# A change to a kernel

A Trainium2 kernel in raw Bass. Each change is traced through the code before it is run; then its result is given, and at the end why.

## The inputs

From the reference program:

~~~python
kernel_name = 'mk_adaln_d2_jaxref_r8_89d2e4'
~~~

The reference program's inputs, by name, type and shape:

~~~text
L0_attn_inputs: float32 [1, 2048, 128]
L0_attn_WQ: float32 [128, 128]
L0_attn_WK: float32 [128, 128]
L0_attn_WV: float32 [128, 128]
L0_ffn_Wr: float32 [128, 16]
L0_ffn_br: float32 [16]
L0_ffn_W1: float32 [16, 128, 512]
L0_ffn_b1: float32 [16, 512]
L0_ffn_W2: float32 [16, 512, 128]
L0_ffn_b2: float32 [16, 128]
L0_c: float32 [1, 128]
L0_wmod: float32 [128, 768]
L1_attn_W_qkvb: float32 [3088, 128]
L1_attn_W_o: float32 [128, 1024]
L1_attn_ln_g: float32 [128]
L1_attn_ln_b: float32 [128]
L1_ffn_gate_w: float32 [128, 16]
L1_ffn_gate_b: float32 [16]
L1_ffn_w1: float32 [16, 128, 176]
L1_ffn_b1: float32 [16, 176]
L1_ffn_w3: float32 [16, 128, 176]
L1_ffn_b3: float32 [16, 176]
L1_ffn_w2: float32 [16, 176, 128]
L1_ffn_b2: float32 [16, 128]
L1_ffn_sw1: float32 [128, 352]
L1_ffn_sb1: float32 [352]
L1_ffn_sw3: float32 [128, 352]
L1_ffn_sb3: float32 [352]
L1_ffn_sw2: float32 [352, 128]
L1_ffn_sb2: float32 [128]
L1_c: float32 [1, 128]
L1_wmod: float32 [128, 768]
~~~

## The kernel

This version passes the check below. Parts that the changes do not touch are left out, as marked.

~~~python
import functools
from contextlib import ExitStack
import concourse.bass as bass
from concourse import mybir
ALU = mybir.AluOpType
ACT = mybir.ActivationFunctionType
AX_X = mybir.AxisListType.X
F32 = mybir.dt.float32
BF16 = mybir.dt.bfloat16
I32 = mybir.dt.int32
U32 = mybir.dt.uint32
P = 128
EPS = 1e-5
def after(eng, sem, n):
    if isinstance(n, int) and n <= 0:
        return
    eng.wait_ge(sem, n)
# ... lines 18 to 40 left out
def run_slots(eng, n, ring, work, look_up=None):
    deepest = max(lag for lag, _ in work)
    entries = [None] * n
    for s in range(n + deepest):
        for lag, stage in work:
            t = s - lag
            if not 0 <= t < n:
                continue
            if stage is None:
                entries[t] = look_up(t, 1)[0]
            else:
                stage(t, t % ring, t // ring, entries[t])
def build(nc, x, WQ, WK, WV, Wr0, br0, W1, b1, W2, b2, c01, wmod0, wmod1,
          WqkvbT, WoT, ln_g, ln_b, Wr1, br1, w1, b1e, w3, b3e, w2, b2e,
          sw1, sb1, sw3, sb3, sw2, sb2, out):
    T, D = x.shape
    NT = T // P
# ... lines 58 to 60 left out
    H1 = w1.shape[2]
    K1 = H1 // 2
# ... lines 63 to 70 left out
    TOPK = 2
    NX = 16
    SLOTS = TOPK * T // P + E - 1
    REGION = T + P
    SPARE = SLOTS - TOPK * T // P
    DUMMY = E * REGION
    ROWS = DUMMY + SPARE * P
    RW = D + 2
    NOWHERE = 1 << 20
    assert D == P and T % (2 * P) == 0 and SLOTS <= P
    xs = [nc.dram_tensor(f"sorted_tokens_{l}", [ROWS, RW], F32, kind="Internal").ap() for l in range(2)]
    ys = [nc.dram_tensor(f"results_{l}", [TOPK * T, D], F32, kind="Internal").ap() for l in range(2)]
    with ExitStack() as ctx:
        def sb(name, shape, dt=F32):
            return ctx.enter_context(nc.sbuf_tensor(name, shape, dt))
        def sem(name):
            return ctx.enter_context(nc.semaphore(name))
        bank = ctx.enter_context(nc.psum_tensor("bank", [P, 8, 512], F32))
        xres = sb("xres", [P, NT * D])
# ... lines 90 to 93 left out
        o13, o2, ob = 0, 2 * E * H1, 2 * E * H1 + 2 * E * D
        w13s = big[:, o13:o13 + 2 * E * H1]
        w2s = big[0:K1, o2:o2 + 2 * E * D]
        bias_big = sb("bias_big", [P, E * H0])
        b2B = sb("b2B", [P, E * D])
        Wa = sb("Wa", [P, 3, D])
        late = sb("late", [P, 4 * HD + NH + 2 * D])
        Wqkvb = late[:, 0:3 * HD + NH]
        Wo = late[:, 3 * HD + NH:4 * HD + NH].rearrange("p (c d) -> p c d", c=HD // P)
        lnB = late[:, 4 * HD + NH:4 * HD + NH + 2 * D].rearrange("p (k d) -> p k d", k=2)
        rows0 = late[:, 0:NT * TOPK * RW].rearrange("p (t k w) -> p t k w", t=NT, k=TOPK)
        Wr = sb("Wr", [P, 2, E])
        brB = sb("brB", [P, 2, E])
        sw13 = sb("sw13", [P, 2, HS])
        sw2s = sb("sw2s", [P, len(SC), D])
        sb13 = sb("sb13", [P, 2, len(SC)])
        cT = sb("cT", [P, 2])
        ident = sb("ident", [P, P])
        band = sb("band", [P, WIN])
        before = sb("before", [P, P], BF16)
        ones = sb("ones", [P, P], BF16)
        zeros = sb("zeros", [P, RW])
        result_row = sb("result_row", [P, NT, TOPK], I32)
        expert_id = sb("expert_id", [P, E])
        region_at = sb("region_at", [P, E])
        upto = sb("upto", [E, E])
        slot_id = sb("slot_id", [P, 1])
        eps = sb("eps", [P, 1])
        sc = sb("sc", [P, 6, 2])
        mcol = sb("mcol", [P, 2, 4])
        gB = sb("gB", [P, 2, 2, D])
        gates = sb("gates", [P, NT, TOPK])
        lnG = sb("lnG", [P, 2, D])
        hblk = sb("hblk", [P, PADT // (2 * BAND)])
        hwin = sb("hwin", [P, 2, NT])
        htot = sb("htot", [P, 1])
        st6 = sb("st6", [P, 3, 4])
        rows_all = sb("rows", [P, 4 * TOPK * RW])
        rows = rows_all[:, :].rearrange("p (b k w) -> p b k w", b=4, k=TOPK)
        macc = sb("macc", [P, 2, 2, E], BF16)
        slot_vals = sb("slot_vals", [P, 2])
        tbl = sb("tbl", [1, 2 * P], I32)
        counts = sb("counts", [1, E], I32)
        tiles_per = sb("tiles_per", [E, P])
        tiles_int = sb("tiles_int", [E, 2, P], I32)
        cumt = sb("cumt", [P, 3, E])
        sl = sb("sl", [P, 3])
        sums = sb("sums", [P, 6, NH])
        qk_sums = sb("qk_sums", [P, 2, NH])
        eb = sb("eb", [P, 4, NH])
        work = sb("work", [P, 7168])
        wmod = work[:, 4352:4352 + 12 * D].rearrange("p (l n) -> p l n", l=2)
        kT = work[:, 0:PADT]
        VW = D + 1
        V = work[:, PADT:PADT + (NT + 1) * VW].rearrange("p (t w) -> p t w", w=VW)
        siluB = work[:, 5888:5888 + 2 * P].rearrange("p (l n) -> p l n", l=2)
# ... lines 150 to 164 left out
        y_all = big[:, 0:2 * NT * D]
        ya = [big[:, ob + 8 * D + D * b:ob + 8 * D + D * (b + 1)] for b in range(4)]
        xg = [work[:, RW * b:RW * b + RW] for b in range(NX)]
        yo = [work[:, 4736 + D * b:4736 + D * b + D] for b in range(NX)]
        yb = [work[:, 6784 + D * b:6784 + D * b + D] for b in range(2)]
# ... lines 170 to 172 left out
        act1 = [work[:, 4384 + 176 * b:4384 + 176 * b + H1] for b in range(2)]
# ... lines 174 to 212 left out
        def ln_scale(dve, n, src, t, b):
            dve.wait_ge(n["rstd"], 2 * t + 2)
            dve.tensor_scalar(n["xn"][b], src, n["mv"][:, b, 0:1], n["r"][:, b, 1:2],
                              ALU.subtract, ALU.mult).then_inc(n["normed"], 1)
        PICK, RANK, GATE = 10, 4, 4
        def router(layer, ln, scale_shift, logits_ps, rank_ps, xT_ps):
            n = f"router{layer}_"
            return {
                "layer": layer, "ln": ln, "ss": scale_shift,
# ... lines 222 to 233 left out
                "sel": sb(n + "sel", [P, 2, 2, 2, E]),
                "pf": sb(n + "pf", [P, 2, 4]),
                "at": sb(n + "at", [P, NT // 2 if layer == 0 else 2, 4], I32),
# ... lines 237 to 243 left out
                "gated": sem(n + "gated"),
                "doubled": sem(n + "doubled") if layer else None,
# ... lines 246 to 259 left out
        def pe_logits(pe, r, t, b):
            pe.wait_ge(r["h"], t + 1)
            pe.matmul(r["logits_ps"][:, b % 2, :], r["hb"][:, b % 2, :], Wr[:, r["layer"], :],
                      start=True, stop=True).then_inc(r["logits"], 1)
        def pick_parts(dve, r):
            def add_bias(t, h, g, k):
                dve.wait_ge(r["logits"], t + 1)
                dve.tensor_tensor(r["lg"][:, h, :, :], r["logits_ps"],
                                  brB[:, r["layer"], :].unsqueeze(1).to_broadcast([P, 2, E]),
                                  ALU.add).then_inc(r["picked"], 1)
# ... lines 270 to 285 left out
            def as_float(t, h, g, k):
                dve.wait_ge(r["picked"], k + 5)
                dve.tensor_scalar(r["tf"][:, h, :, :], r["ti"][:, h, :, 0:2], 1.0, None, ALU.mult
# ... lines 289 to 295 left out
            def both(t, h, g, k):
                dve.wait_ge(r["picked"], k + 9)
                after(dve, r["rank"], g - 1)
                dve.tensor_tensor(r["pick"][:, h, :, :], r["hot"][:, h, :, 0, :], r["hot"][:, h, :, 1, :],
                                  ALU.add).then_inc(r["picked"], 1)
# ... lines 301 to 306 left out
        def act_exps(act, r, t, b, q):
# ... lines 308 to 311 left out
            after(act, r["gated"], GATE * (g - 1))
            act.activation(r["ex"][:, h, :], r["dx"][:, h, :], ACT.Exp).then_inc(r["exps"], 1)
        def pe_rank(pe, r, t, b, q):
# ... lines 315 to 319 left out
            for i in range(2):
                o = r["rank_ps"][:, i, :]
                pe.matmul(o, before[:, :], r["pick"][:, h, i, :], start=True, stop=False)
                if i:
                    pe.matmul(o, ones[:, :], r["pick"][:, h, 0, :], start=False, stop=False)
                pe.matmul(o, ones[:, :], macc[:, r["layer"], 0, :], start=False, stop=False)
                last = pe.matmul(o, ones[:, :], macc[:, r["layer"], 1, :], start=False, stop=True)
            last.then_inc(r["rank"], 1)
        def place_parts(dve, r):
            def by_expert(t, h, g, k):
                dve.wait_ge(r["rank"], g + 1)
                dve.tensor_tensor(r["rk"][:, h, :, :], r["rank_ps"],
                                  region_at[:, :].unsqueeze(1).to_broadcast([P, 2, E]),
                                  ALU.add).then_inc(r["placed"], 1)
                dve.tensor_tensor(macc[:, r["layer"], :, :], macc[:, r["layer"], :, :], r["pick"][:, h, :, :],
                                  ALU.add).then_inc(r["placed"], 1)
            def chosen(t, h, g, k):
                dve.wait_ge(r["placed"], k + 1)
                dve.tensor_tensor(r["sel"][:, h, :, :, :], r["hot"][:, h, :, :, :],
                                  r["rk"][:, h, :, :].unsqueeze(2).to_broadcast([P, 2, 2, E]),
                                  ALU.mult).then_inc(r["placed"], 1)
                dve.wait_ge(r["exps"], g + 1)
                dve.reduce_sum(r["se"][:, h, 0, :], r["ex"][:, h, 0:2 * E].rearrange("p (i e) -> p i e", i=2),
                               AX_X).then_inc(r["gated"], 1)
            def summed(t, h, g, k):
                dve.wait_ge(r["placed"], k + 3)
                dve.reduce_sum(r["pf"][:, h, :], r["sel"][:, h, :, :, :].rearrange("p i k e -> p (i k) e"),
                               AX_X).then_inc(r["placed"], 1)
                dve.wait_ge(r["gated"], GATE * g + 1)
                dve.reciprocal(r["se"][:, h, 1, :], r["se"][:, h, 0, :]).then_inc(r["gated"], 1)
            def stored(t, h, g, k):
                if r["layer"] == 1 and t >= 4:
                    dve.wait_ge(r["sent"][h], 16 * (t - 1 - 2 * h))
                dve.wait_ge(r["placed"], k + 4)
                dve.tensor_scalar(r["at"][:, g if r["layer"] == 0 else h, :], r["pf"][:, h, :], 1.0, None, ALU.mult
                                  ).then_inc(r["gated"], 1)
                dve.wait_ge(r["gated"], GATE * g + 2)
                at = rows0[:, t - 1:t + 1, :, D + 1] if r["layer"] == 0 else gates[:, t - 1:t + 1, :]
                dve.tensor_tensor(at,
                                  r["ex"][:, h, 2 * E:2 * E + 4].rearrange("p (i k) -> p i k", i=2),
                                  r["se"][:, h, 1, :].unsqueeze(2).to_broadcast([P, 2, 2]),
                                  ALU.mult).then_inc(r["gated"], 1)
            return [of_group(part, RANK) for part in (by_expert, chosen, summed, stored)]
        def pool_double(pool, r, t, b):
            pool.wait_ge(r["ln"]["normed"], t + 1)
            settle(pool, passed)
            pool.tensor_copy(rows[:, b, 1, 0:D], rows[:, b, 0, 0:D]).then_inc(r["doubled"], 1)
            pool.tensor_copy(rows[:, b, :, D:D + 1].rearrange("p k a -> p (k a)").bitcast(I32),
                             result_row[:, bass.ds(t, 1), :].rearrange("p a k -> p (a k)")).then_inc(r["doubled"], 1)
        own = {2: [rows0[:, t, 0, 0:D] for t in range(NT)], 5: [rows[:, b, 0, 0:D] for b in range(4)]}
        ln2, ln3, ln4, ln5 = (layer_norm(f"ln{k}", own.get(k)) for k in range(2, 6))
        stats1 = sb("ln1_all_stats", [P, NT, 6])
        mv1, r1 = sb("ln1_all_mv", [P, NT, 2]), sb("ln1_all_r", [P, 2, NT])
        small = [bank[:, 6, 2 * E * i:2 * E * (i + 1)].rearrange("p (i e) -> p i e", i=2) for i in range(2)]
        small[1] = bank[:, 7, 0:2 * E].rearrange("p (i e) -> p i e", i=2)
        router0 = router(0, ln2, (mcol[:, 0, 2:3], mcol[:, 0, 3:4]), *small,
                         bank[:, 5, 0:P])
        small1 = [bank[:, 7, 3 * P + 2 * E * i:3 * P + 2 * E * (i + 1)].rearrange("p (i e) -> p i e", i=2)
                  for i in range(2)]
        router1 = router(1, ln5, (mcol[:, 1, 2:3], mcol[:, 1, 3:4]), *small1,
                         bank[:, 7, 2 * P:3 * P])
        turned1, beta = bank[:, 7, 0:P], bank[:, 7, P:P + NH]
        attn1 = bank[:, 6, 0:P]
        ends = (0, 7)
        routers = [router0, router1]
# ... lines 385 to 398 left out
        e_x = [sem(f"e_x{b}") for b in range(NX)]
        e_y = [sem(f"e_y{b}") for b in range(NX)]
        e_yb = sem("e_biased_result")
        e_xT, e_xTc, e_h, e_hb, e_hT, e_hTc, e_o, e_yo = (
            sem("e_xT"), sem("e_xTc"), sem("e_hidden"), sem("e_hb"), sem("e_hT"), sem("e_hTc"),
            sem("e_out"), sem("e_yo"))
# ... lines 405 to 415 left out
        g_first = sem("g_first_added")
        g_x, g_st = sem("g_x"), sem("g_stored")
        g_g = e_x[:NT // 2]
        w2_scaled = sem("w2_scaled")
        def zero_rows(eng, engine, l, first, count):
            eng.wait_ge(t_counted, l + 1)
            for a in range(first, first + count, 8):
                n = table(engine, counts, 0, T)(a, 8)
                for i in range(8):
                    eng.dma_start(xs[l][bass.ds(n[i] + (a + i) * REGION, P), :], zeros[:, :]).then_inc(z_sent, 16)
        def table(engine, entries, at, top):
            def look_up(t, count):
                _, values = nc.values_load_multi_w_load_instructions(
                    entries[0:1, bass.ds(t + at, count)], engines=[engine], min_val=0, max_val=top,
                    skip_runtime_bounds_check_because="experts are made with a minimum against E - 1, rows and "
                                                      "counts come from the counts of at most T tokens")
                return values
            return look_up
        def uses(b):
            return len(range(b, SLOTS, NX))
        def moved(l, t):
            return 16 * (l * uses(t % NX) + t // NX)
        def all_row(ap, n):
            return ap.rearrange("(a n) -> a n", a=1).to_broadcast([P, n])
        def xt(t):
            return xres[:, bass.ds(t * D, D)]
        block = ctx.enter_context(nc.Block())
        @block.sync
        def _(sp):
            sp.dma_start(cT[:, :], c01).then_inc(ld_silu, 16)
            for g in range(NT // 4):
                sp.dma_start(xres[:, 4 * g * D:4 * (g + 1) * D].rearrange("p (t d) -> p t d", d=D),
# ... lines 448 to 458 left out
            for e in range(E):
                sp.wait_ge(b_x, e * NT // E + 1)
                sp.dma_start(bias_big[:, e * H0:(e + 1) * H0], all_row(b1[e, :], H0)).then_inc(ld_w0, 16)
                sp.dma_start(b2B[:, e * D:(e + 1) * D], all_row(b2[e, :], D)).then_inc(ld_w0, 16)
# ... lines 463 to 475 left out
            for l in range(2):
# ... lines 477 to 482 left out
                def load(t, b, q, row):
                    if l or t >= NX:
                        after(sp, e_xT, l * SLOTS + t - NX + 1)
# ... lines 486 to 488 left out
                    sp.dma_start(xg[b], xs[l][bass.ds(row, P), :]).then_inc(e_x[b], 16)
                rows_written()
                run_slots(sp, SLOTS, NX, [(0, None), (0, load)], table(mybir.EngineType.SP, tbl, 0, ROWS - P))
                if l == 0:
                    load_layer1()
                for b in range(NX):
                    sp.wait_ge(e_y[b], 16 * (l + 1) * uses(b))
                def weights1(t, b, q):
                    e = bass.ds(t, 1)
                    w13v = w13s.rearrange("p (e k h) -> p e k h", e=E, k=2)
                    bv = bias_big[:, 0:2 * E * H1].rearrange("p (e k h) -> p e k h", e=E, k=2)
                    for k, (w, bias) in enumerate(((w1, b1e), (w3, b3e))):
                        sp.dma_start(w13v[:, e, k, :], w[e, :, :].rearrange("e d h -> d e h")).then_inc(ld_w1, 16)
                        sp.dma_start(bv[:, e, k, :], bias[e, :].rearrange("(a e) h -> a e h", a=1)
                                     .to_broadcast([P, 1, H1])).then_inc(ld_w1, 16)
                    sp.dma_start(w2s.rearrange("p (e c d) -> p e c d", e=E, c=2)[:, e, :, :],
                                 w2[e, :, :].rearrange("e (c p) d -> p e c d", p=K1)).then_inc(ld_w1, 16)
                    sp.dma_start(b2B[:, :].rearrange("p (e d) -> p e d", e=E)[:, e, :],
                                 b2e[e, :].rearrange("(a e) d -> a e d", a=1).to_broadcast([P, 1, D])).then_inc(ld_w1, 16)
                def results(t, b, q):
                    if b % 2:
                        return
                    if not (isinstance(t, int) and t < 4):
                        sp.wait_ge(d_x, 2 * (t - 2))
                        settle(sp, passed)
                    sp.dma_start(big[:, ob + 2 * D * b:ob + 2 * D * (b + 2)].rearrange("p (a e) -> p a e", a=2),
                                 pair_rows(0, t)).then_inc(d_g[b // 2], 16)
                def pair_rows(l, t):
                    return (ys[l].rearrange("(n k) d -> n (k d)", k=TOPK)[bass.ds(t * P, 2 * P), :]
                            .rearrange("(a p) e -> p a e", a=2))
                if l == 0:
                    sp.wait_ge(e_o, SLOTS)
                    sp.wait_ge(e_yo, SLOTS)
                    run_tiles(sp, NT, 4, [(0, results), (2, weights1)])
                else:
                    for h in range(NT // 2):
                        sp.dma_start(y_all[:, 4 * D * h:4 * D * (h + 1)].rearrange("p (a e) -> p a e", a=2),
                                     pair_rows(1, 2 * h)).then_inc(g_g[h], 16)
                    for h in range(NT // 2):
                        sp.wait_ge(g_x, 2 * h + 2)
                        sp.dma_start(out[2 * h * P:2 * (h + 1) * P, :].rearrange("(a p) d -> p a d", a=2),
                                     xres[:, 2 * h * D:2 * (h + 1) * D].rearrange("p (a d) -> p a d", a=2)
                                     ).then_inc(g_st, 16)
            sp.wait_ge(g_st, 16 * (NT // 2))
        @block.gpsimd
        def _(pool):
            pool.memset(zeros[:, :], 0.0)
            pool.memset(eps[:, :], EPS)
            pool.memset(ones[:, :], 1.0)
            pool.memset(macc[:, :, :, :], 0.0)
            pool.memset(hT[:, 0:BAND], 0.0)
            pool.memset(hT[:, BAND + T:PADT], 0.0)
            pool.memset(kT[:, 0:BAND], 0.0)
            pool.memset(kT[:, BAND + T:PADT], 0.0)
            pool.memset(rows_all[:, :], 0.0)
            pool.iota(result_row[:, :, :], [[TOPK * P, NT], [1, TOPK]], base=0, channel_multiplier=TOPK)
            pool.memset(ident[:, :], 0.0)
            pool.memset(band[:, :], 1.0)
            pool.memset(before[:, :], 1.0)
            pool.memset(upto[:, :], 1.0)
            pool.iota(expert_id[:, :], [[1, E]], base=0, channel_multiplier=0, allow_small_or_imprecise_dtypes=True)
            pool.iota(region_at[:, :], [[REGION, E]], base=0, channel_multiplier=0, allow_small_or_imprecise_dtypes=True)
            pool.iota(slot_id[:, :], [[0, 1]], base=0, channel_multiplier=1,
                      allow_small_or_imprecise_dtypes=True).then_inc(s_consts, 1)
            pool.wait_ge(s_consts, 1)
# ... lines 554 to 572 left out
            pool.tensor_copy(rows0[:, :, :, D:D + 1].rearrange("p t k a -> p (t k a)").bitcast(I32),
# ... lines 574 to 580 left out
            def send0(t, b, q):
# ... lines 582 to 585 left out
                pool.wait_ge(router0["gated"], GATE * (g + 1))
                for i in range(2):
                    for k in range(TOPK):
                        c = 2 * i + k
                        pool.indirect_dma_start(xs[0], bass.IndirectOffsetOnAxis(router0["at"][:, g, c:c + 1], 0),
                                                rows0[:, t - 1 + i, k, :], None).then_inc(router0["sent"][b // 2], 16)
            pool.wait_ge(a_tail, TAILS)
            run_unrolled(NT, 4, [(0, send0)])
            def scatter_results(l):
                def stage(t, b, q, e):
                    pool.wait_ge(e_yo, l * SLOTS + t + 1)
                    pool.indirect_dma_start(ys[l], bass.IndirectOffsetOnAxis(xg[b][:, D:D + 1].bitcast(I32), 0),
                                            yo[b], None,
                                            bounds_check=TOPK * T - 1, oob_is_err=False).then_inc(e_y[b], 16)
                return stage
            run_slots(pool, SLOTS, NX, [(0, scatter_results(0))])
            def add_results(t, b, q):
                pool.wait_ge(d_g[b // 2], 16 * (q + 1))
                for k in range(TOPK):
                    after(pool, d_x, 2 * t + k)
                    pool.tensor_tensor(xt(t), xt(t), yg[b][:, k * D:(k + 1) * D], ALU.add).then_inc(d_x, 1)
            def product(t, b, q):
                pool.wait_ge(d_f, 2 * t + 2)
                f = ef[b % 2]
                pool.tensor_tensor(rf[b % 2][:, 0:HD], f[:, 0:HD], f[:, HD:2 * HD], ALU.mult).then_inc(d_qk, 1)
            def residual(t, b, q):
                pool.wait_ge(ln4["normed"], t + 1)
                pool.tensor_tensor(ya[b], ln4["xn"][b], lnG[:, 0, :], ALU.mult).then_inc(d_y, 1)
                pool.wait_ge(d_y, 3 * t + 1)
                pool.tensor_tensor(ya[b], ya[b], lnG[:, 1, :], ALU.add).then_inc(d_y, 1)
                pool.wait_ge(d_y, 3 * t + 2)
                pool.tensor_tensor(xt(t), xt(t), ya[b], ALU.add).then_inc(d_y, 1)
            def double1(t, b, q):
                pool_double(pool, router1, t, b)
            def send1(i):
                def stage(t, b, q):
                    if b % 2 == 0:
                        return
                    h, g = b // 2, 2 * q + b // 2
                    pool.wait_ge(router1["gated"], GATE * g + 3)
                    pool.wait_ge(router1["doubled"], 2 * (t + i) if i else 2 * t)
                    for k in range(TOPK):
                        c = 2 * i + k
                        pool.indirect_dma_start(xs[1], bass.IndirectOffsetOnAxis(router1["at"][:, h, c:c + 1], 0),
                                                rows[:, b - 1 + i, k, :], None).then_inc(router1["sent"][h], 16)
                return stage
            run_unrolled(NT, 4, [
                (10, double1), (8, residual), (6, product), (11, send1(1)), (11, send1(0)), (1, add_results)])
            pool.wait_ge(ld_w1, 96 * E)
            w = w2s.rearrange("p (e d) -> p e d", d=D)
            pool.tensor_tensor(w, w, gB[0:K1, 1, 1, :].unsqueeze(1).to_broadcast([K1, 2 * E, D]),
                               ALU.mult).then_inc(w2_scaled, 1)
            run_slots(pool, SLOTS, NX, [(0, scatter_results(1))])
        @block.scalar
        def _(act):
            act.dma_start(wmod[:, 0, :], wmod0).then_inc(ld_c, 16)
            act.preload_act_table_set("natural_log_exp_and_others")
            for k, w in ((1, WK), (2, WV)):
                act.dma_start(Wa[:, k, :], w).then_inc(ld_attn, 16)
            act.wait_ge(ld_silu, 16)
            act.activation(sc[:, 0, :], cT[:, :], ACT.Exp, scale=-1.0).then_inc(s_silu_act, 1)
            act.dma_start(wmod[:, 1, :], wmod1).then_inc(ld_c1, 16)
            act.dma_start(Wa[:, 0, :], WQ).then_inc(ld_attn, 16)
            act.wait_ge(s_consts, 3)
# ... lines 650 to 697 left out
            def tokens(l, scale_shift):
                def stage(t, b, q, e):
                    act.wait_ge(e_xT, l * SLOTS + t + 1)
                    after(act, e_h, l * SLOTS + t - 1)
# ... lines 702 to 709 left out
            run_slots(act, SLOTS, NX, [(0, tokens(0, router0["ss"])), (2, relu)])
# ... lines 711 to 740 left out
            def keep(t, b, q):
                act.wait_ge(router1["h"], t + 1)
                act.copy(hT[:, bass.ds(t * P, P)], router1["hb"][:, b % 2, :]).then_inc(f_in, 1)
            def modulate1(t, b, q):
                act_modulate(act, router1, t, b)
            def exps1(t, b, q):
                act_exps(act, router1, t, b, q)
# ... lines 748 to 764 left out
            def silu(t, b, q, e):
                act.wait_ge(e_hb, SLOTS + t + 1)
                act.wait_ge(e_hT, SLOTS + t - 1)
                act.activation(act1[b % 2], hb[b % 2][:, 0:H1], ACT.Silu).then_inc(e_silu, 1)
            def act_turned(t, b, q, e):
                act.wait_ge(e_hT, SLOTS + t + 1)
                act.wait_ge(e_o, SLOTS + t - 1)
                act.copy(hbT[b % 2][0:K1, 0:2 * P], bank[0:K1, 3 + b % 2, 0:2 * P]).then_inc(e_hTc, 1)
            run_slots(act, SLOTS, NX, [(2, silu), (0, tokens(1, router1["ss"])), (3, act_turned)])
        @block.vector
        def _(dve):
# ... lines 776 to 781 left out
            link(dve.tensor_scalar(sc[:, 1, :], sc[:, 0, :], 1.0, None, ALU.add))
            link(dve.reciprocal(sc[:, 2, :], sc[:, 1, :]))
            link(dve.tensor_tensor(sc[:, 3, :], sc[:, 2, :], cT[:, :], ALU.mult))
            dve.tensor_copy(siluB[:, :, :], sc[:, 3, :].unsqueeze(2).to_broadcast([P, 2, P])).then_inc(s_mod_used, 1)
            def stats(g):
                dve.wait_ge(ld_x[g], 16)
                settle(dve, passed)
                for t in range(4 * g, 4 * g + 4):
                    dve.bn_stats(stats1[:, t, :], xt(t)).then_inc(a_st, 1)
# ... lines 791 to 795 left out
            def columns(l):
                cols = bank[:, 7, 4 * l:4 * l + 4].rearrange("p (k i) -> p k i", k=2)
                mcols = mcol[:, l, :].rearrange("p (k i) -> p k i", k=2)
                dve.tensor_scalar(mcols[:, :, 0], cols[:, :, 0], 1.0, None, ALU.mult).then_inc(s_mod_ready, 1)
                dve.tensor_scalar(mcols[:, :, 1], cols[:, :, 1], 1.0, None, ALU.add).then_inc(s_mod_ready, 1)
            def gate_vectors():
                g = bank[:, 6, :].rearrange("p (c n) -> p c n", c=4)
                link(dve.tensor_scalar(gtmp[:, 0, :, :], g, -1.0, None, ALU.mult))
                link(dve.tensor_tensor(gtmp[:, 1, :, :], gtmp[:, 0, :, :], g, ALU.max))
                link(dve.tensor_scalar(gtmp[:, 0, :, :], gtmp[:, 1, :, :], 0.25, None, ALU.max))
                link(dve.tensor_scalar(gtmp[:, 2, :, :], g, 0.0, 2.0, ALU.is_ge, ALU.mult))
                link(dve.scalar_tensor_tensor(gB[:, :, :, :].rearrange("p l k n -> p (l k) n"), gtmp[:, 2, :, :], -1.0,
                                              gtmp[:, 0, :, :], ALU.add, ALU.mult))
            def values(g):
                dve.wait_ge(a_vp, g + 1)
                dve.tensor_tensor(V[:, 4 * g:4 * (g + 1), 0:D],
                                  bank[:, 4 + g % 2, :].rearrange("p (i n) -> p i n", i=4),
                                  gB[:, 0, 0, :].unsqueeze(1).to_broadcast([P, 4, D]), ALU.mult).then_inc(a_v, 1)
            def scaled(g):
                dve.wait_ge(a_rstd, 2 * g + 2)
                after(dve, a_xT, g - 1)
                for t in range(4 * g, 4 * g + 4):
                    dve.tensor_scalar(xn1[:, t % 8, :], xt(t), mv1[:, t, 0:1], r1[:, 1, t:t + 1],
                                      ALU.subtract, ALU.mult).then_inc(a_n, 1)
# ... lines 820 to 836 left out
            def block_sums(g):
                n = 8 + (g == NT // 4 - 1)
                dve.wait_ge(a_h, g + 1)
                dve.reduce_sum(hblk[:, 8 * g:8 * g + n],
# ... lines 841 to 849 left out
            dve.reduce_sum(htot[:, :], hblk[:, :], AX_X).then_inc(a_hs, 1)
            even = hblk[:, 0:2 * NT].rearrange("p (t k) -> p t k", k=2)
            dve.tensor_tensor(hwin[:, 0, :], even[:, :, 0], even[:, :, 1], ALU.add).then_inc(a_hs, 1)
            dve.wait_ge(a_hs, NT // 4 + 2)
            dve.scalar_tensor_tensor(hwin[:, 1, :], hwin[:, 0, :], htot[:, :],
                                     hblk[:, 1:2 * NT + 1].rearrange("p (t k) -> p t k", k=2)[:, :, 1],
                                     ALU.subtract, ALU.add).then_inc(a_hs, 1)
            values(NT // 4 - 1)
            dve.wait_ge(a_vp, NT // 4 + 1)
            dve.tensor_tensor(V[0:2 * BAND, NT, 0:D], bank[0:2 * BAND, 4, 0:D],
                              gB[0:2 * BAND, 0, 0, :], ALU.mult).then_inc(a_v, 1)
            dve.wait_ge(s_consts, 3)
            def outside_rows(half):
                def stage(t, b, q):
# ... lines 864 to 869 left out
                    for g in (2 * half, 2 * half + 1):
                        dve.wait_ge(a_w, g + 1)
                        dve.scalar_tensor_tensor(ends_of[half][2 * BAND:2 * BAND + 1, 4 * (g % 2):4 * (g % 2) + 4, 0:D],
                                                 bank[2 * BAND:2 * BAND + 1, 6 + g % 2, :].rearrange("p (i n) -> p i n", i=4),
                                                 -1.0, gB[2 * BAND:2 * BAND + 1, 0, 0, :].unsqueeze(1).to_broadcast([1, 4, D]),
                                                 ALU.mult, ALU.mult).then_inc(a_wr, 1)
                return stage
            def masked(t, b, q):
# ... lines 878 to 880 left out
                dve.tensor_tensor_reduce(sm[:, b % 2, 0:WIN], bank[:, 1 + b % 2, 0:WIN], band[:, :],
                                         float(D) ** -0.5, 0.0, ALU.mult, ALU.max, st6[:, 0, b:b + 1]).then_inc(b_sm, 1)
            def negated(t, b, q):
                dve.wait_ge(b_sm, t + 1)
                dve.tensor_scalar(st6[:, 2, b:b + 1], st6[:, 0, b:b + 1], -1.0, None, ALU.mult).then_inc(b_nm, 1)
# ... lines 886 to 888 left out
            def add_attended(t, b, q):
                dve.wait_ge(b_inv, t + 1)
                dve.scalar_tensor_tensor(xt(t), bank[:, 4, 0:D], st6[:, 1, b:b + 1], xt(t),
                                         ALU.mult, ALU.add).then_inc(b_x, 1)
            def measure2(t, b, q):
                dve.wait_ge(b_x, t + 1)
                ln_stats(dve, ln2, xt(t), t, b)
            def moments2(t, b, q):
                ln_moments(dve, ln2, t, b)
            def norm2(t, b, q):
                dve.wait_ge(ln2["rstd"], 2 * t + 2)
                dve.tensor_scalar(rows0[:, t, :, 0:D], xt(t).unsqueeze(1).to_broadcast([P, TOPK, D]),
                                  ln2["mv"][:, b, 0:1], ln2["r"][:, b, 1:2],
                                  ALU.subtract, ALU.mult).then_inc(ln2["normed"], 1)
# ... lines 903 to 911 left out
            def tiles_of_experts(l):
# ... lines 913 to 915 left out
                step(1, dve.tensor_scalar(tiles_int[:, 0, :], by_row, float(P - 1), None, ALU.add))
                step(2, dve.tensor_scalar(tiles_int[:, 1, :], tiles_int[:, 0, :], 7, None, ALU.logical_shift_right))
                step(3, dve.tensor_copy(tiles_per[:, :], tiles_int[:, 1, :]))
            def places_of_slots(l):
# ... lines 920 to 923 left out
                step(6, dve.tensor_tensor(cumt[:, 2, :], cumt[:, 0, :], cumt[:, 1, :], ALU.mult))
                step(7, dve.reduce_sum(sl[:, 0:1], cumt[:, 1, :], AX_X))
                step(8, dve.reduce_max(sl[:, 1:2], cumt[:, 2, :], AX_X))
                step(9, dve.tensor_scalar(sl[:, 2:3], sl[:, 1:2], slot_id[:, :], -float(P), ALU.subtract, ALU.mult))
                step(10, dve.scalar_tensor_tensor(slot_vals[:, 0:1], sl[:, 0:1], float(REGION), sl[:, 2:3],
                                                  ALU.mult, ALU.add))
# ... lines 930 to 937 left out
            def biased(l, width):
                def stage(t, b, q, e):
                    dve.wait_ge(e_h, l * SLOTS + t + 1)
                    after(dve, e_hT, t - 1) if l == 0 else after(dve, e_act, t - 1)
                    dve.tensor_tensor(hb[b % 2][:, 0:width], bank[:, 1 + b % 2, 0:width],
                                      bias_big[:, bass.ds(e * width, width)], ALU.add).then_inc(e_hb, 1)
                return stage
            def result(t, b, q, e):
                dve.wait_ge(e_o, t + 1)
                after(dve, e_yo, t - 1)
                dve.tensor_tensor(yb[b % 2], bank[:, 5 + b % 2, 0:D], b2B[:, bass.ds(e * D, D)],
                                  ALU.add).then_inc(e_yb, 1)
            def gated_result(t, b, q, e):
                dve.wait_ge(e_yb, t + 1)
                after(dve, e_y[b], moved(0, t))
                dve.scalar_tensor_tensor(yo[b], yb[b % 2], xg[b][:, D + 1:D + 2], gB[:, 0, 1, :],
                                         ALU.mult, ALU.mult).then_inc(e_yo, 1)
            dve.wait_ge(ld_w0, 32 + 32 * E)
            experts = table(mybir.EngineType.DVE, tbl, P, E - 1)
            run_slots(dve, SLOTS, NX, [(1, biased(0, H0)), (4, result), (0, None), (4, gated_result)], experts)
            dve.wait_ge(ld_l1, 16 * (4 + 2 * (1 + len(SC)) + len(SC) + 1))
            for k in range(2):
                link(dve.tensor_tensor(lnG[:, k, :], lnB[:, k, :], gB[:, 1, 0, :], ALU.mult))
            for c, (a, m) in enumerate(SC):
                m += c == len(SC) - 1
                link(dve.tensor_tensor(sw2s[0:m, c, :], sw2s[0:m, c, :], gB[0:m, 1, 1, :], ALU.mult))
            def measure3(t, b, q):
                dve.wait_ge(d_x, 2 * t + 2)
                ln_stats(dve, ln3, xt(t), t, b)
            def feature(k):
                def stage(t, b, q):
                    dve.wait_ge(d_e, 4 * t + 2 * k + 2)
                    dve.scalar_tensor_tensor(ef[b % 2][:, k * HD:(k + 1) * HD],
                                             bank[:, 2 * k:2 * k + 2, :].rearrange("p a n -> p (a n)"), 0.0,
                                             ef[b % 2][:, k * HD:(k + 1) * HD], ALU.max, ALU.add).then_inc(d_f, 1)
                return stage
            def feature_sums(t, b, q):
                dve.wait_ge(d_f, 2 * t + 2)
                dve.reduce_sum(qk_sums[:, :, :], ef[b % 2].rearrange("p (k h d) -> p k h d", k=2, h=NH), AX_X).then_inc(d_sum, 1)
            def sums_product(t, b, q):
                dve.wait_ge(d_sum, DS * t + 1)
                dve.tensor_tensor(sums[:, 1, :], qk_sums[:, 0, :], qk_sums[:, 1, :], ALU.mult).then_inc(d_sum, 1)
            def sigmoid_product(t, b, q):
                dve.wait_ge(d_eb, 3 * t + 3)
                dve.wait_ge(d_sum, DS * t + 2)
                dve.scalar_tensor_tensor(sums[:, 2, :], eb[:, 3, :], 1.0, sums[:, 1, :], ALU.add, ALU.mult
# ... lines 984 to 987 left out
            def sigmoid(t, b, q):
                dve.wait_ge(d_sum, DS * t + 4)
                dve.tensor_tensor(sums[:, 4, :], sums[:, 3, :], eb[:, 2, :], ALU.mult).then_inc(d_sum, 1)
            def qk_reduced(t, b, q):
                dve.wait_ge(d_qk, t + 1)
                dve.reduce_sum(sums[:, 0, :], rf[b % 2][:, 0:HD].rearrange("p (h d) -> p h d", h=NH), AX_X).then_inc(d_sum, 1)
            def coefficient(t, b, q):
                dve.wait_ge(d_sum, DS * t + 6)
                dve.scalar_tensor_tensor(sums[:, 5, :], sums[:, 0, :], float(DH) ** -0.5, sums[:, 4, :],
                                         ALU.mult, ALU.mult).then_inc(d_sum, 1)
            def weighted(t, b, q):
# ... lines 999 to 1002 left out
                for k in range(2):
                    n = NH // 2
                    dve.tensor_tensor(vc[:, k * 512:(k + 1) * 512].rearrange("p (h d) -> p h d", h=n),
                                      bank[:, 4 + k, :].rearrange("p (h d) -> p h d", h=n),
                                      sums[:, 5, k * n:(k + 1) * n].unsqueeze(2).to_broadcast([P, n, DH]),
                                      ALU.mult).then_inc(d_sum, 1)
# ... lines 1009 to 1014 left out
            def measure5(t, b, q):
                dve.wait_ge(d_y, 3 * t + 3)
                ln_stats(dve, ln5, xt(t), t, b)
            def norm5(t, b, q):
                wait_rows_sent(dve, router1, t, b)
                ln_scale(dve, ln5, xt(t), t, b)
            def moments3(t, b, q):
                ln_moments(dve, ln3, t, b)
            def scale3(t, b, q):
                after(dve, d_xT, t - 1)
                ln_scale(dve, ln3, xt(t), t, b)
# ... lines 1026 to 1029 left out
            picks, places = pick_parts(dve, router1), place_parts(dve, router1)
# ... lines 1031 to 1036 left out
            def shared_gate(t):
                after(dve, f_o, t - 1)
                for c, (a, m) in enumerate(SC):
                    dve.wait_ge(f_h, 2 * (len(SC) * t + c) + 2)
                    dve.wait_ge(f_a, len(SC) * t + c + 1)
                    dve.scalar_tensor_tensor(sh_gated[t % 2][c][0:m, :], bank[0:m, 3 + c, :], sb13[0:m, 1, c:c + 1],
                                             sh_silu[c][0:m, :], ALU.add, ALU.mult).then_inc(f_g, 1)
            def shared_add(t):
                dve.wait_ge(f_o, t + 1)
                xi = xres[:, t * 512:(t + 1) * 512]
                dve.tensor_tensor(xi, xi, bank[:, 6, :], ALU.add).then_inc(f_x, 1)
            tiles_of_experts(1)
            for d in range(2):
                dve.memset(sh_gated[d][-1][last_rows:last_rows + 1, :], 1.0).then_inc(f_one, 1)
            shared_gate(0)
            places_of_slots(1)
            shared_gate(1)
            slots_as_row(1)
            shared_add(0)
            shared_gate(2)
            shared_add(1)
            shared_gate(3)
            shared_add(2)
            shared_add(3)
            def result1(t, b, q, e):
                dve.wait_ge(e_o, SLOTS + t + 1)
                after(dve, e_y[b], moved(1, t))
                dve.tensor_tensor(yo[b], bank[:, 5 + b % 2, 0:D], b2B[:, bass.ds(e * D, D)],
                                  ALU.add).then_inc(e_yo, 1)
            def gated(t, b, q, e):
                dve.wait_ge(e_silu, t + 1)
                dve.tensor_tensor(act1[b % 2], act1[b % 2], hb[b % 2][:, H1:2 * H1], ALU.mult).then_inc(e_act, 1)
            dve.wait_ge(ld_w1, 96 * E)
            link(dve.tensor_tensor(b2B[:, :].rearrange("p (e d) -> p e d", e=E), b2B[:, :].rearrange("p (e d) -> p e d", e=E),
                                   gB[:, 1, 1, :].unsqueeze(1).to_broadcast([P, E, D]), ALU.mult))
            run_slots(dve, SLOTS, NX, [(1, biased(1, 2 * H1)), (2, gated), (0, None), (5, result1)], experts)
            def add_result(t, k):
                y = y_all[:, (2 * t + k) * D:(2 * t + k + 1) * D]
                dve.scalar_tensor_tensor(xt(t), y, gates[:, t, k:k + 1], xt(t),
                                         ALU.mult, ALU.add).then_inc((g_first, g_x)[k], 1)
            for h in range(NT // 2):
                dve.wait_ge(g_g[h], 16 * (2 * uses(h) + 1))
                for t in (2 * h, 2 * h + 1):
                    add_result(t, 0)
                for t in (2 * h, 2 * h + 1):
                    dve.wait_ge(g_first, t + 1)
                    add_result(t, 1)
        @block.tensor
        def _(pe):
            pe.wait_ge(s_mod_used, 1)
            pe.wait_ge(ld_c, 16)
            def mod_columns(l):
                for k in range(2):
                    for i in range(2):
                        c = 4 * l + 2 * k + i
                        last = pe.matmul(bank[:, 7, c:c + 1], wmod[:, l, (3 * k + i) * D:(3 * k + i + 1) * D],
                                         sc[:, 3, l:l + 1], start=True, stop=True)
                return last
            def mod_rows(l):
                for k in range(2):
                    last = pe.matmul(bank[:, 6, (2 * l + k) * D:(2 * l + k + 1) * D], siluB[:, l, :],
                                     wmod[:, l, (3 * k + 2) * D:(3 * k + 3) * D], start=True, stop=True)
                return last
            def turn(g):
                pe.wait_ge(a_n, 4 * (g + 1))
                after(pe, a_h, g - 1)
                for i in range(4):
                    last = pe.transpose(bank[:, g % 2, i * P:(i + 1) * P], xn1[:, (4 * g + i) % 8, :], ident[:, :])
                last.then_inc(a_xT, 1)
            def key_group(g):
                pe.wait_ge(a_h, g + 1)
                after(pe, a_k, g - 1)
# ... lines 1109 to 1153 left out
            def query(t, b, q):
                after(pe, b_qT, t)
                pe.matmul(bank[:, 0, 0:P], Wa[:, 0, :], hT[:, bass.ds(t * P + BAND, P)],
                          start=True, stop=True).then_inc(b_q, 1)
            def score(t, b, q):
# ... lines 1159 to 1162 left out
                pe.matmul(bank[:, 1 + b % 2, 0:WIN], qT[:, b % 2, :], kT[:, bass.ds(t * P, WIN)],
# ... lines 1164 to 1212 left out
            experts = table(mybir.EngineType.PE, tbl, P, E - 1)
            def slot_turn(l):
                def stage(t, b, q, e):
                    pe.wait_ge(e_x[b], moved(l, t) + 16)
                    after(pe, e_xTc, l * SLOTS + t - 1)
                    pe.transpose(bank[:, ends[b % 2], 0:P], xg[b][:, 0:D], ident[:, :]).then_inc(e_xT, 1)
                return stage
            def slot_hidden(l, w, width):
                def stage(t, b, q, e):
                    pe.wait_ge(e_xTc, l * SLOTS + t + 1)
                    after(pe, e_hb, l * SLOTS + t - 1)
                    pe.matmul(bank[:, 1 + b % 2, 0:width], xgT[b % 2], w[:, bass.ds(e * width, width)],
# ... lines 1225 to 1232 left out
            def slot_out(t, b, q, e):
                pe.wait_ge(e_hTc, t + 1)
                after(pe, e_yb, t - 1)
                for c in range(C0):
                    last = pe.matmul(bank[:, 5 + b % 2, 0:D], hbT[b % 2][:, c * P:(c + 1) * P],
                                     W2s[:, bass.ds(e * H0 + c * D, D)], start=(c == 0), stop=(c == C0 - 1))
                last.then_inc(e_o, 1)
            pe.wait_ge(ld_w0, 32 + 32 * E)
            run_slots(pe, SLOTS, NX, [(1, slot_hidden(0, W1s, H0)), (0, slot_turn(0)), (2, slot_turn_hidden),
                                      (3, slot_out), (0, None)], experts)
            pe.wait_ge(e_yo, SLOTS)
            pe.wait_ge(ld_l1, 16 * (4 + 2 * (1 + len(SC)) + len(SC) + 1))
            def bank7_read(hidden, betas, routed, picked, placed):
                after(pe, d_h, min(hidden, NT - 1) + 1)
                after(pe, d_eb, 3 * min(betas, NT - 1) + 2)
                after(pe, router1["h"], min(routed, NT - 1) + 1)
                after(pe, router1["picked"], PICK * ((min(picked, NT - 1) - 1) // 2) + 1)
                after(pe, router1["placed"], RANK * ((min(placed, NT - 1) - 1) // 2) + 1)
# ... lines 1251 to 1282 left out
            def rank1(t, b, q):
                if b % 2:
                    bank7_read(hidden=t + 5, betas=t + 5, routed=t + 1, picked=t, placed=t - 1)
                pe_rank(pe, router1, t, b, q)
            def router_turn1(t, b, q):
                bank7_read(hidden=t + 4, betas=t + 4, routed=t - 1, picked=t - 1, placed=t - 2)
                pe_transpose(pe, router1, t, b)
            def router_logits1(t, b, q):
                bank7_read(hidden=t + 5, betas=t + 4, routed=t, picked=t - 1, placed=t - 1)
                pe_logits(pe, router1, t, b)
# ... lines 1293 to 1321 left out
                                         start=(c == 0), stop=(c == len(SC) - 1))
                last.then_inc(f_o, 1)
            pe.wait_ge(d_eb, 3 * NT)
            count_experts(1)
            shared_hidden(1)
            cumulate_tiles(1)
            pe.wait_ge(f_one, 2)
            shared_out(0)
            shared_hidden(2)
            turn_slots(1)
            shared_out(1)
            shared_hidden(3)
            shared_out(2)
            shared_out(3)
            pe.wait_ge(f_x, T // 512)
            pe.wait_ge(t_ready, 2)
            def slot_turn_act(t, b, q, e):
                pe.wait_ge(e_act, t + 1)
                after(pe, e_hTc, SLOTS + t - 1)
                for c in range(2):
                    last = pe.transpose(bank[0:K1, 3 + b % 2, c * P:(c + 1) * P], act1[b % 2][:, c * K1:(c + 1) * K1],
                                        ident[:, :])
                last.then_inc(e_hT, 1)
            def slot_out1(t, b, q, e):
                pe.wait_ge(e_hTc, SLOTS + t + 1)
                after(pe, e_yo, SLOTS + t - 1)
                for c in range(2):
                    last = pe.matmul(bank[:, 5 + b % 2, 0:D], hbT[b % 2][0:K1, c * P:(c + 1) * P],
                                     w2s[:, bass.ds(e * 2 * D + c * D, D)], start=(c == 0), stop=(c == 1))
                last.then_inc(e_o, 1)
            pe.wait_ge(ld_w1, 96 * E)
            pe.wait_ge(w2_scaled, 1)
            run_slots(pe, SLOTS, NX, [(1, slot_hidden(1, w13s, 2 * H1)), (0, slot_turn(1)), (3, slot_turn_act),
                                      (4, slot_out1), (0, None)], experts)
def kernel(**inputs):
    import numpy as np
    import concourse.bacc as bacc
    from concourse.bass_utils import run_bass_kernel_spmd
    a = {k: np.ascontiguousarray(v) for k, v in inputs.items()}
    T, D = a["L0_attn_inputs"].shape[1:]
    NH, DH = 16, 64
    qkvb = a["L1_attn_W_qkvb"].reshape(NH, 3 * DH + 1, D)
    blocks = [qkvb[:, k * DH:(k + 1) * DH].reshape(NH * DH, D) for k in range(3)] + [qkvb[:, 3 * DH]]
    f = "L1_ffn_"
    arrays = {
        "x": a["L0_attn_inputs"].reshape(T, D), "WQ": a["L0_attn_WQ"], "WK": a["L0_attn_WK"], "WV": a["L0_attn_WV"],
        "Wr0": a["L0_ffn_Wr"], "br0": a["L0_ffn_br"], "W1": a["L0_ffn_W1"], "b1": a["L0_ffn_b1"],
        "W2": a["L0_ffn_W2"], "b2": a["L0_ffn_b2"],
        "c01": np.stack([a["L0_c"].reshape(D), a["L1_c"].reshape(D)], axis=1),
        "wmod0": a["L0_wmod"], "wmod1": a["L1_wmod"],
# ... lines 1372 to 1388 left out
~~~

## The check

Each version is built for the chip and then run in the instruction-level simulator with its race detector on. The run must end, and the outputs must be finite and agree with the reference within bounds. A version can fail by a data race, a semaphore race, a deadlock, NaN or inf, wrong values, a read of memory that it has not written, or a refusal by the build. The simulator fills memory that was never written with NaN and refuses most reads of bytes that still belong to an earlier tile.

## Change 1, to the kernel above

~~~diff
--- before.py
+++ after.py
@@ -343,7 +343,7 @@
                                AX_X).then_inc(r["gated"], 1)
             def summed(t, h, g, k):
                 dve.wait_ge(r["placed"], k + 3)
-                dve.reduce_sum(r["pf"][:, h, :], r["sel"][:, h, :, :, :].rearrange("p i k e -> p (i k) e"),
+                dve.reduce_max(r["at"][:, (g if r["layer"] == 0 else h), :], r["sel"][:, h, :, :, :].rearrange("p i k e -> p (i k) e"),
                                AX_X).then_inc(r["placed"], 1)
                 dve.wait_ge(r["gated"], GATE * g + 1)
                 dve.reciprocal(r["se"][:, h, 1, :], r["se"][:, h, 0, :]).then_inc(r["gated"], 1)
~~~

### Trace

1. The diff has one hunk, in `summed` of `place_parts`, shared by `router0` and `router1`. The destination moves from `r["pf"][:, h, :]` (F32, `[P, 2, 4]`) to `r["at"][:, (g if r["layer"] == 0 else h), :]` (I32). The opcode goes from `reduce_sum` to `reduce_max`. The source `sel` and the increment of `placed` stay.

2. Does max give the same number as sum? `chosen` writes `sel = hot * rk` over E experts. `both` adds the two `hot` rows to form `pick`, so each `hot[..., k, :]` appears to be a one-hot row, and `rk` is a rank plus `REGION * e`, which is not negative. One nonzero non-negative entry among zeros has max equal to sum. The value holds.

3. Are the shapes legal? The source rearranges to `p (i k) e`, which is `[P, 4, E]`, and reducing over X gives `[P, 4]`. `at[:, g, :]` is `[P, 4]`. The output is in SBUF with a 4-byte dtype, and existing code (`stored`) already writes `at` from fp32 on the vector engine. The Trainium skill does not say that a max with an int32 output is refused. No refusal follows from the printed lines.

4. Do the counts on `placed` still add up? RANK is 4 per group: `by_expert` twice, `chosen` once, `summed` once. For g = 0, `summed` waits for 3 and brings it to 4, and `stored` waits for `k + 4` = 4. For g = 1, k = 4 and the values are 7 and 8. `gated` gets one each from `chosen`, `summed` and two from `stored`, which is GATE = 4. No wait is starved.

5. Who reads `pf` now? `stored` is not in the diff and still runs `dve.tensor_scalar(r["at"][:, g if r["layer"] == 0 else h, :], r["pf"][:, h, :], 1.0, None, ALU.mult)`. Before the change `summed` was the printed writer of `pf`. Among the printed lines no memset, copy or other stage writes `"pf"`; it is declared as its own `sb(n + "pf", [P, 2, 4])`, so no alias fills it. The Pool memsets cover `zeros`, `eps`, `ones`, `macc`, `hT`, `kT`, `rows_all` and others, not `pf`.

6. First trip by hand, layer 0, g = 0, h = 0. `summed` puts the right four rows into `at[:, 0, :]` and `placed` reaches 4. `stored` passes its wait, reads `pf[:, 0, :]`, which nothing has written, and overwrites `at[:, 0, :]` with the conversion of that fill times 1.0. For g = 1, h = 1, `pf[:, 1, :]` is equally unwritten. Every later group, the last included, meets the same. The correct indices are lost each time.

7. What follows downstream? `send0` waits for `GATE * (g + 1)`, then uses `router0["at"][:, g, c:c + 1]` as the row offset into `xs[0]`, which has ROWS rows. That indirect DMA is printed with no `bounds_check`. A NaN turned to an integer is no valid row, so even were the first read let through, the scatter would address outside `xs[0]`.

8. Is there a race on `at`? In layer 0 each g has its own slice, and `stored`'s write is ordered behind `summed` by `placed`. In layer 1 the slice is h, shared by groups g and g + 2. `stored` guards its write with `dve.wait_ge(r["sent"][h], 16 * (t - 1 - 2 * h))`: at t = 5, h = 0 that is 64, four DMAs of 16. The new write in `summed` comes before that wait. `norm5` calls `wait_rows_sent` on an earlier stage, which may cover it, but its body and the layer 1 stage list are left out, so this stays undecided.

9. Can layer 1 matter first? `router1` works only after the layer 0 experts and their results, far behind the first `stored` of `router0`. Any layer 1 overlap is met later.

10. Weighing: the read of unwritten `pf` is certain on every schedule and comes in the first group of layer 0, followed by an out-of-range scatter index. The layer 1 overlap is only possible and later. NaN as such is the neighbouring label, but the value goes straight into an int32 index, so the forecast is a read of never-written memory or the out-of-bounds access it causes.

Verdict before the run: it reads memory that it has not written, or goes out of bounds (chance of passing: 2 in 100).

### Result

The version read memory that it had not written, or went out of bounds.

~~~text
RuntimeError: Attempt to read data for sbuf tensor router0_pf (id: 81) accessed memory that's uninitialized
~~~

## Trying a fix

Steps 5 and 6 hold: `router0_pf` in the message is `pf`, which `stored` still reads although `summed` now fills `at`. The stale conversion must go, `GATE` must drop to 3, and layer 1's `sent` wait (step 8) must move before the new write.

~~~diff
--- before.py
+++ after.py
@@ -215,5 +215,5 @@
             dve.tensor_scalar(n["xn"][b], src, n["mv"][:, b, 0:1], n["r"][:, b, 1:2],
                               ALU.subtract, ALU.mult).then_inc(n["normed"], 1)
-        PICK, RANK, GATE = 10, 4, 4
+        PICK, RANK, GATE = 10, 4, 3
         def router(layer, ln, scale_shift, logits_ps, rank_ps, xT_ps):
             n = f"router{layer}_"
@@ -343,4 +343,6 @@
                                AX_X).then_inc(r["gated"], 1)
             def summed(t, h, g, k):
+                if r["layer"] == 1 and t >= 4:
+                    dve.wait_ge(r["sent"][h], 16 * (t - 1 - 2 * h))
                 dve.wait_ge(r["placed"], k + 3)
                 dve.reduce_max(r["at"][:, (g if r["layer"] == 0 else h), :], r["sel"][:, h, :, :, :].rearrange("p i k e -> p (i k) e"),
@@ -349,9 +351,5 @@
                 dve.reciprocal(r["se"][:, h, 1, :], r["se"][:, h, 0, :]).then_inc(r["gated"], 1)
             def stored(t, h, g, k):
-                if r["layer"] == 1 and t >= 4:
-                    dve.wait_ge(r["sent"][h], 16 * (t - 1 - 2 * h))
                 dve.wait_ge(r["placed"], k + 4)
-                dve.tensor_scalar(r["at"][:, g if r["layer"] == 0 else h, :], r["pf"][:, h, :], 1.0, None, ALU.mult
-                                  ).then_inc(r["gated"], 1)
                 dve.wait_ge(r["gated"], GATE * g + 2)
                 at = rows0[:, t - 1:t + 1, :, D + 1] if r["layer"] == 0 else gates[:, t - 1:t + 1, :]
~~~

No printed line reads `pf` any more. `gated` rises by three per group, and its last increment follows the wait for `k + 4`, so a send still comes after the index write. `send1` waits for `GATE * g + 3`, now the whole group. The earlier `sent` wait needs only sends of two groups before. The main risk is a left-out wait with a literal count on `gated`; the printed ones use `GATE`, so a pass is likely. Chance of passing: 84 in 100.

The patched version passed the check.

The patched version passed; it was not run on a chip. The patch cures the fault and keeps the max and the direct write. It adds one ordering: in `send1`, `GATE * g + 3` now also waits for the gate product. That the `sent` wait "must move" is unproven, since `wait_rows_sent` is left out and no run tested that hunk alone. The declaration `sb(n + "pf", [P, 2, 4])` has no printed user left and could go.

## Why change 1 failed

The rule is the check's own: a version can fail by a read of memory that it has not written, and here `stored`'s read of `pf` is one. Before the change, the sum in `summed` wrote what `stored` converts, ordered by `placed`; a wait cannot replace a missing write.

A chip would be harmed too (not run): `stored` would overwrite the correct rows in `at` with whatever `pf` held, and `send0` uses them as offsets into `xs[0]`, so tokens would miss their correct rows.

The trace in hindsight. The forecast was right, for the real cause, and steps 5 and 6 decided it. Step 2 leaned on one-hot rows whose making is left out; the patched version, which uses the max alone, agreed with the reference on the check's inputs. It also shows that the build accepts the int32 output of step 3. Step 8 stays undecided: `wait_rows_sent` is not printed, the failing run stopped earlier, and the patched version waits for `sent` before the early write. Step 7's scatter was never reached with bad rows.

To carry over. When a change redirects an instruction's output to another buffer, search for every remaining reader of the old buffer and confirm that something still writes it first.
